# A change to a kernel

A Trainium2 kernel in raw Bass. Each change is traced through the code before it is run; then its result is given, and at the end why.

## The inputs

From the reference program:

~~~python
kernel_name = 'mk_prb_d2_jaxref_r8_8b8ce5'
~~~

The reference program's inputs, by name, type and shape:

~~~text
L0_attn_x: float32 [8, 512, 128]
L0_attn_w_qkv: float32 [384, 128]
L0_attn_b_qkv: float32 [384]
L0_attn_w_out: float32 [128, 128]
L0_attn_b_out: float32 [128]
L0_ffn_Ws1: float32 [128, 64]
L0_ffn_Ws2: float32 [64, 128]
L0_ffn_W1: float32 [8, 128, 64]
L0_ffn_W2: float32 [8, 64, 128]
L0_ffn_Wr: float32 [128, 8]
L1_attn_w_in: float32 [384, 128]
L1_attn_w_out: float32 [128, 128]
L1_attn_beta: float32 [16, 11]
L1_ffn_gamma_light: float32 [128]
L1_ffn_wq_light: float32 [128, 512]
L1_ffn_wkv_light: float32 [128, 1024]
L1_ffn_wo_light: float32 [512, 128]
L1_ffn_q_routing_token: float32 [128]
L1_ffn_kv_routing_token: float32 [128]
L1_ffn_gamma_heavy: float32 [128]
L1_ffn_wq_heavy: float32 [128, 512]
L1_ffn_wkv_heavy: float32 [1024, 128]
L1_ffn_wo_heavy: float32 [512, 128]
~~~

## The kernel

This version passes the check below. Parts that the changes do not touch are left out, as marked.

~~~python
import math
from contextlib import ExitStack
import concourse.bass as bass
from concourse import mybir
from concourse.alu_op_type import AluOpType as ALU
ACT = mybir.ActivationFunctionType
F32 = mybir.dt.float32
BF16 = mybir.dt.bfloat16
I32 = mybir.dt.int32
AX = mybir.AxisListType
P = 128
B, S, D = 8, 512, 128
T = S // P
H0, HD0 = 16, 8
NEG = -1e30
EPS = 1e-5
Q_PART = (0, 0, 1, 1, 0, 2)
K_PART = (0, 1, 0, 1, 2, 0)
ROW_POS = HD0 * len(Q_PART)
ROW_MAX = ROW_POS + 1
ROWS = ROW_MAX + 3
class Chain:
    def __init__(self, eng, sem, turn=0, per=0):
        self.eng, self.sem, self.base, self.per, self.n = eng, sem, turn * per, per, 0
    def __call__(self, ins, held=None):
        self.n += 1
        ins.then_inc(self.sem, 1)
        self.eng.wait_ge(self.sem, self.base + self.n)
        if held is not None:
            self.eng.sem_inc(held, 1)
    def close(self):
        assert self.per in (0, self.n), (self.per, self.n)
def inv_sqrt(dve, link, v, y, t, steps=4):
    link(dve.tensor_scalar(y.bitcast(I32), v.bitcast(I32), 1, None, ALU.logical_shift_right))
    link(dve.tensor_scalar(y.bitcast(I32), y.bitcast(I32), -1.0, float(0x5F3759DF), ALU.mult, ALU.add))
    for _ in range(steps):
        link(dve.tensor_tensor(t, y, y, ALU.mult))
        link(dve.scalar_tensor_tensor(t, t, -0.5, v, ALU.mult, ALU.mult))
        link(dve.scalar_tensor_tensor(y, t, 1.5, y, ALU.add, ALU.mult))
class Mem:
    def __init__(self, nc, ctx, phase=""):
        self.nc, self.ctx, self.phase = nc, ctx, phase
    def sb(self, name, shape, dt=F32):
        return self.ctx.enter_context(self.nc.sbuf_tensor(self.phase + name, shape, dt))
    def sem(self, name):
        return self.ctx.enter_context(self.nc.semaphore(self.phase + name))
def setup(nc, g, w):
    with ExitStack() as ctx:
        m = Mem(nc, ctx)
        nat = m.sb("nat", [P, 16, P])
        loaded, w_loaded, ident_made, ident_b, turned, moved, made, beta_ld, mb = (m.sem(n) for n in (
# ... lines 52 to 54 left out
        ps = g.ps
        @block.sync
        def _(sp):
            with nc.allow_non_contiguous_dma(reason="columns of small vectors"):
# ... lines 59 to 64 left out
                for dst, src in (
# ... lines 66 to 71 left out
                    (g.bo[:], w["L0_attn_b_out"].rearrange("(a d) -> a d", a=1).to_broadcast([P, P])),
# ... lines 73 to 83 left out
                for h in range(H0):
                    sp.dma_start(betac[HD0 * h:HD0 * h + HD0, :],
                                 w["L1_attn_beta"][h:h + 1, :].to_broadcast([HD0, 11])).then_inc(beta_ld, 16)
            sp.wait_ge(loaded, 16 * n)
        @block.gpsimd
        def _(pool):
            pool.memset(g.ident[:], 1.0).then_inc(made, 1)
            pool.memset(g.maskb[:], 0.0).then_inc(made, 1)
# ... lines 92 to 94 left out
            pool.affine_select(out=g.ident[:], in_=g.ident[:], compare_op=ALU.is_equal, fill=0.0, base=0,
                               pattern=[[-1, P]], channel_multiplier=1).then_inc(ident_made, 1)
            pool.affine_select(out=g.maskb[:, 0, :], in_=g.maskb[:, 0, :], compare_op=ALU.is_ge, fill=NEG, base=0,
                               pattern=[[-1, P]], channel_multiplier=1).then_inc(made, 1)
            pool.affine_select(out=g.maskb[:, 1, :], in_=g.maskb[:, 1, :], compare_op=ALU.is_ge, fill=NEG, base=0,
                               pattern=[[1, P]], channel_multiplier=-1).then_inc(made, 1)
            pool.affine_select(out=g.blk[:], in_=g.blk[:], compare_op=ALU.is_ge, fill=0.0, base=0,
                               pattern=[[-HD0, H0], [0, HD0]], channel_multiplier=1).then_inc(made, 1)
            pool.wait_ge(made, 7)
            pool.affine_select(out=g.blk[:], in_=g.blk[:], compare_op=ALU.is_ge, fill=0.0, base=HD0 - 1,
                               pattern=[[HD0, H0], [0, HD0]], channel_multiplier=-1).then_inc(made, 1)
# ... lines 106 to 110 left out
                pool.affine_select(out=g.selm[:], in_=g.selm[:], compare_op=ALU.not_equal, fill=-1.0, base=-8 * c,
                                   pattern=[[-1, 8], [0, P]], channel_multiplier=1).then_inc(made, 1)
            pool.wait_ge(made, 13)
            pool.wait_ge(ident_made, 1)
            pool.tensor_copy(g.identb[:], g.ident[:]).then_inc(ident_b, 1)
            pool.wait_ge(made, 9)
            pool.wait_ge(ident_b, 1)
        @block.tensor
        def _(pe):
            pe.wait_ge(ident_made, 1)
            pe.wait_ge(w_loaded, 80)
            for c in range(16):
                ins = pe.transpose(ps[:, c // 4, (c % 4) * P:(c % 4 + 1) * P], nat[:, c, :], g.ident[:])
            ins.then_inc(turned, 1)
        @block.vector
        def _(dve):
            dve.wait_ge(turned, 1)
            dve.tensor_copy(g.wt[:, 0:4, :], ps[:, 0, :]).then_inc(moved, 1)
            dve.tensor_copy(g.wt[:, 4:8, :], ps[:, 1, :]).then_inc(moved, 1)
            for c in (0, 1):
                heads = ps[:, 2 + c, :].rearrange("p (h k d) -> p h k d", h=4, k=2)
                for k, dst in ((0, g.wkh), (1, g.wvh)):
                    dve.tensor_copy(dst[:, c * 256:c * 256 + 256].rearrange("p (h d) -> p h d", h=4),
                                    heads[:, :, k, :]).then_inc(moved, 1)
            dve.wait_ge(made, 9)
            dve.wait_ge(beta_ld, 16 * H0)
            for k in range(11):
# ... lines 138 to 146 stand in the diff
        st = m.sb("bn_parts", [P, T, 6])
        mv = m.sb("mean_var", [P, T, 2])
# ... lines 149 to 404 stand in the diff
        m = Mem(nc, ctx, "gt_")
        top = m.sb("top8", [P, N, 8])
        d = m.sb("gate_d", [P, 4, N])
        total = m.sb("gate_total", [P, 1])
        topped, exped, dch, counted, summed, flagged = (m.sem(n) for n in "topped exped dch counted summed flagged".split())
        block = ctx.enter_context(nc.Block())
        @block.vector
        def _(dve):
            link = Chain(dve, dch)
            for t in range(N):
                ins = dve.max(top[:, t, :], g.logits[:, t, :])
            link(ins)
            dve.tensor_tensor(d[:, 0, :], top[:, :, 1], top[:, :, 0], ALU.subtract).then_inc(topped, 1)
            dve.wait_ge(exped, 1)
            link(dve.tensor_scalar(d[:, 2, :], d[:, 1, :], 1.0, None, ALU.add))
            link(dve.reciprocal(d[:, 3, :], d[:, 2, :]))
            link(dve.tensor_scalar(d[:, 3, :], d[:, 3, :], 1.0, None, ALU.is_ge))
            link(dve.tensor_tensor(g.gate[:], g.logits[:], top[:, :, 0:1].to_broadcast([P, N, 8]), ALU.is_equal))
            link(dve.tensor_tensor(g.gate[:], g.gate[:],
                                   d[:, 3, :].rearrange("p (n a) -> p n a", a=1).to_broadcast([P, N, 8]), ALU.mult))
            dve.tensor_reduce(total[:], g.gate[:], AX.XY, ALU.add).then_inc(counted, 1)
            dve.wait_ge(summed, 1)
            dve.tensor_copy(g.any_gate[:], g.ps[:, 0, 0:1]).then_inc(flagged, 1)
            dve.wait_ge(flagged, 1)
        @block.scalar
        def _(act):
            act.wait_ge(topped, 1)
            act.activation(d[:, 1, :], d[:, 0, :], ACT.Exp).then_inc(exped, 1)
# ... lines 433 to 436 left out
def routed_experts(nc, g):
    with ExitStack() as ctx:
        m = Mem(nc, ctx, "ex_")
        ps = g.ps
# ... lines 441 to 445 left out
        (e_set, gate_copied, g_turned, gT_made, h_made, spread, relu_made, squared, gated, y_made, added) = (
            m.sem(n) for n in (
                "e_set gate_copied g_turned gT_made h_made spread relu_made squared gated y_made added").split())
        block = ctx.enter_context(nc.Block())
        @block.sync
        def _(sp):
            for turns in (added, g_turned, gated, squared, y_made):
                sp.sem_inc(turns, 1)
# ... lines 454 to 461 left out
        def _(pe):
            with pe.If(pe.value_load(g.any_gate[0:1, 0:1]) > 0):
                pe.wait_ge(e_set, 2)
                with pe.Fori(0, B) as i:
                    pe.wait_ge(gate_copied, i + 1)
                    for t in range(T):
                        ins = pe.transpose(ps[0:8, 0, t * P:(t + 1) * P], gate[:, t, :], g.ident[:])
                    ins.then_inc(g_turned, 1)
                    pe.wait_ge(gT_made, i + 1)
                    for c in range(4):
                        pe.wait_ge(squared, i * 4 + c + 1)
                        pe.matmul(ps[:, 1 + c % 2, :], lhsT=g.w1[:, 2 * c:2 * c + 2, :],
                                  rhs=g.xnT_all[:, bass.ds(i * S, S)], start=True, stop=True).then_inc(h_made, 1)
# ... lines 475 to 485 left out
        def _(act):
            with act.If(act.value_load(g.any_gate[0:1, 0:1]) > 0):
                with act.Fori(0, B) as i:
                    act.wait_ge(g_turned, i + 2)
                    act.copy(gT[:], ps[0:8, 0, :]).then_inc(gT_made, 1)
                    for c in range(4):
                        act.wait_ge(h_made, i * 4 + c + 1)
                        act.wait_ge(gated, i * 4 + 1)
                        act.activation(r[:, c, :], ps[:, 1 + c % 2, :], ACT.Relu).then_inc(relu_made, 1)
        @block.vector
        def _(dve):
            with dve.If(dve.value_load(g.any_gate[0:1, 0:1]) > 0):
                with dve.Fori(0, B) as i:
# ... lines 499 to 508 left out
                    x_b = g.xs[:, bass.ds(i * T, T), :]
                    dve.tensor_tensor(x_b, ps[:, 5, :].rearrange("p (t d) -> p t d", t=T), x_b, ALU.add).then_inc(added, 1)
                dve.wait_ge(added, B + 1)
def layer1(nc, g):
    HL, HDL = 8, 64
    with ExitStack() as ctx:
        m = Mem(nc, ctx, "l1_")
        ps = g.ps
        st = m.sb("bn_parts", [P, T, 6])
        mv = m.sb("mean_var", [P, T, 2])
        sm = m.sb("small", [P, 8, T])
        xn = m.sb("xn", [P, T, P])
        xr_now = m.sb("xr_now", [P, T, P])
        sq = m.sb("squares", [P, P])
        xnT = m.sb("xnT", [P, S])
# ... lines 524 to 534 left out
        mx = m.sb("mx", [P, 8])
        mrest = m.sb("mrest", [P, 8])
        mpart = m.sb("mpart", [P, 3, 8], BF16)
        mT = m.sb("mT", [24, P], BF16)
        PT = m.sb("PT", [P, 2, S])
        rsum = m.sb("rsum", [P, 2, 4])
        o = m.sb("o", [P, 4, 2, HDL])
        oT = m.sb("oT", [P, 4, P])
# ... lines 543 to 581 left out
        def _(pe):
            pe.wait_ge(ones_set, 3)
            with pe.Fori(0, B) as i:
# ... lines 585 to 630 left out
                for w in range(T):
                    u = i * T + w
                    tok = slice(w * P, (w + 1) * P)
                    for h in range(HL):
                        c, par = divmod(h, 2)
                        rows = slice(64 * par, 64 * par + 64)
# ... lines 637 to 644 left out
                    for h in range(HL):
                        c, par = divmod(h, 2)
                        rows = slice(64 * par, 64 * par + 64)
# ... lines 648 to 711 left out
        def _(dve):
            dve.wait_ge(ones_set, 3)
            with dve.Fori(0, B) as i:
                link = Chain(dve, dch, i, 76)
                x_b = g.xs[:, bass.ds(i * T, T), :]
# ... lines 717 to 755 left out
                for t in range(T):
                    bank = (0, 1, 6, 7)[t]
# ... lines 758 to 765 left out
                for w in range(T):
# ... lines 767 to 774 left out
                    O = ps[:, 4:6, 0:4 * (HDL + 1)].rearrange("p b (c d) -> p b c d", c=4)
# ... lines 776 to 785 left out
KEEP = (256, 128)
# ... lines 787 to 790 left out
ROUTES = 2 * B
def routing(nc, g):
    with ExitStack() as ctx:
        m = Mem(nc, ctx, "rt_")
        ps = g.ps
# ... lines 796 to 798 left out
        part = m.sb("part", [P, 1])
# ... lines 800 to 856 left out
        def _(dve):
# ... lines 858 to 899 left out
            for k in range(KEEP[0] // 8):
                rows = slice(0, ROUTES) if k < KEEP[1] // 8 else slice(0, B)
# ... lines 902 to 914 left out
def heavy(nc, g, out):
    HL, HDL = 8, 64
    NK, NQ = KEEP
    KT = NK // P
    with ExitStack() as ctx:
        m = Mem(nc, ctx, "hv_")
        ps = g.ps
# ... lines 922 to 928 left out
        mx = m.sb("mx", [P, 8])
        mrest = m.sb("mrest", [P, 8])
        mpart = m.sb("mpart", [P, 3, 8], BF16)
        mT = m.sb("mT", [24, P], BF16)
        PT = m.sb("PT", [P, 2, KT, S])
        rsum = m.sb("rsum", [P, 2, 4])
        o = m.sb("o", [P, 4, 2, HDL])
        oT = m.sb("oT", [P, 4, P])
# ... lines 937 to 954 left out
        def _(pe):
            with pe.Fori(0, B) as i:
# ... lines 957 to 984 left out
                for h in range(HL):
                    c, par = divmod(h, 2)
                    rows = slice(64 * par, 64 * par + 64)
# ... lines 988 to 993 left out
                for j in range(KT):
                    for h in range(HL):
                        c, par = divmod(h, 2)
                        rows = slice(64 * par, 64 * par + 64)
# ... lines 998 to 1085 left out
        self.ps = ctx.enter_context(nc.psum_tensor("ps", [P, 8, 512], F32))
        self.xs = m.sb("xs", [P, B * T, P])
        self.ident = m.sb("ident", [P, P])
        self.identb = m.sb("identb", [P, P], BF16)
        self.maskb = m.sb("maskb", [P, 2, P], BF16)
# ... lines 1091 to 1095 left out
        self.wt = m.sb("wt", [P, 8, P])
        self.wkh, self.wvh = m.sb("wkh", [P, 512]), m.sb("wvh", [P, 512])
        self.ws1, self.ws2, self.wr = m.sb("ws1", [P, 64]), m.sb("ws2", [64, P]), m.sb("wr", [P, 8])
        self.w1, self.w2 = m.sb("w1", [P, 8, 64]), m.sb("w2", [P, 4, P])
        self.bqkv, self.bv, self.bo = m.sb("bqkv", [P, 3]), m.sb("bv", [P, P]), m.sb("bo", [P, P])
# ... lines 1101 to 1103 left out
        self.logits = m.sb("logits", [P, B * T, 8])
        self.gate = m.sb("gate", [P, B * T, 8])
        self.any_gate = m.sb("any_gate", [P, 1], I32)
        self.xnT_all = m.sb("kept_x", [P, B * S])
# ... lines 1108 to 1140 left out
~~~

## The check

Each version is built for the chip and then run in the instruction-level simulator with its race detector on. The run must end, and the outputs must be finite and agree with the reference within bounds. A version can fail by a data race, a semaphore race, a deadlock, NaN or inf, wrong values, a read of memory that it has not written, or a refusal by the build. The simulator fills memory that was never written with NaN and refuses most reads of bytes that still belong to an earlier tile. The race detector takes semaphore waits and drains, with what follows from them, as order. Queue order serves between TensorE's matmuls and transposes, except in the row-tile case below; on another engine it does not order a compute instruction's write after an earlier compute instruction's read, whatever the distance. It also counts as data races, when nothing orders them, two engines on one PSUM bank and 32-partition quadrant, reads included; two matmuls from different row tiles of one tiling mode into one bank and quadrant; and two Pool instructions in which different Q7 cores both read or both write the same 16 partitions, the cores being counted from each operand's start partition. A wait on an engine's compute instruction covers its earlier compute instructions. Most reads of SBUF or PSUM bytes last written under another tensor's name are refused, padding included.

## Change 1, to the kernel above

~~~diff
--- before.py
+++ after.py
@@ -138,9 +138,36 @@
                 dve.tensor_scalar(g.mbeta[:, k, :], g.blk[:], betac[:, k:k + 1], None, ALU.mult).then_inc(mb, 1)
             dve.wait_ge(mb, 11)
             dve.wait_ge(moved, 6)
+PRIME = 3
+def upto(b, per, n):
+    value = b * per + n + PRIME
+    return max(value, 1) if isinstance(value, int) else value
+MAX_UNITS = [(3, (h,)) for h in range(4)] + [(2, (h,)) for h in range(4)] + [(1, (0, 1)), (1, (2, 3)), (0, (0, 1, 2, 3))]
+GROUPS = H0 // 4
+N_MAX = GROUPS * len(MAX_UNITS)
+EXP_UNITS = [(grp, kt, pair) for grp in range(GROUPS) for kt in range(T) for pair in range(2)]
+N_EXP = len(EXP_UNITS)
+def l0_plan(p2, p1, front):
+    at = {}
+    def put(u, *step):
+        at.setdefault(u, []).append(step)
+    if p1:
+        put(1, "v"), put(3, "hidden"), put(5, "logits")
+        for k in range(N_MAX):
+            put(3 + k * 29 / N_MAX, "max", k)
+        for grp in range(GROUPS):
+            put(3 + ((grp + 1) * len(MAX_UNITS) + 1) * 29 / N_MAX, "minus_max", grp)
+    if front:
+        put(8.1, "norm"), put(9.6, "turn"), put(12.1, "project", 0), put(14.1, "project", 1), put(36, "lay_out")
+    if p2:
+        for u in range(N_EXP):
+            put(u, "scores", u)
+            put(u + 2.01, "weigh", u)
+        for grp in range(GROUPS):
+            put(8 * grp + 11.2, "turn_out", grp)
+        put(44, "out_turn"), put(45, "out_project")
+    return [step for u in sorted(at) for step in at[u]]
 def layer0(nc, g, w):
-    PAIRS = H0 // 2
-    UNITS = T * PAIRS
     with ExitStack() as ctx:
         m = Mem(nc, ctx, "l0_")
         ps = g.ps
@@ -149,256 +176,337 @@
         rstd = m.sb("rstd", [P, 3, T])
         xn = m.sb("xn", [P, T, P])
         xnT = m.sb("xnT", [P, S])
-        full = m.sb("full", [P, 2, S])
-        rest = m.sb("rest", [P, 2, S])
+        full = m.sb("full", [P, S])
+        rest = m.sb("rest", [P, S])
         part = m.sb("part", [P, 2, 3, S], BF16)
-        qS = m.sb("qS", [ROWS, H0, S], BF16)
-        kS = m.sb("kS", [ROWS, H0, S], BF16)
+        qS = [m.sb(f"qS{a}", [ROWS, H0, S], BF16) for a in range(2)]
+        kS = [m.sb(f"kS{a}", [ROWS, H0, S], BF16) for a in range(2)]
         pos = m.sb("pos", [1, S], BF16)
-        va = m.sb("va", [P, T, H0, HD0 + 1])
+        va = [m.sb(f"va{a}", [P, T, H0, 32]) for a in range(2)]
         bq = m.sb("bq", [P, 1])
         hr = m.sb("hr", [64, S])
-        h2 = m.sb("h2", [64, S])
-        mx = m.sb("mx", [P, T, H0])
-        mrest = m.sb("mrest", [P, T, H0])
-        mpart = m.sb("mpart", [P, T, 3, H0], BF16)
-        mT = m.sb("mT", [3 * H0, S], BF16)
+        h2 = [m.sb(f"h2{a}", [64, S]) for a in range(2)]
+        mx = m.sb("mx", [P, T, 4])
+        mrest = m.sb("mrest", [P, T, 4])
+        mpart = m.sb("mpart", [P, T, 3, 4], BF16)
+        mT = m.sb("mT", [12, S], BF16)
         PT = m.sb("PT", [P, 2, 2, S])
-        rsum = m.sb("rsum", [P, T, H0])
+        OT = m.sb("OT", [P, S])
+        rsum = m.sb("rsum", [P, T, 4])
         o = m.sb("o", [P, T, P])
         oT = m.sb("oT", [P, S])
-        (x_seen, xn_made, turned, xnT_made, qk_proj, v_proj, h_proj, evac, split, laid, mlaid, v_made, relu, squared,
-         scored, maxed, m_made, m_turned, mT_made, st_made, exped, pv_done, o_made, o_turned, oT_made, acc_made, x_made,
-         x_bias, dch, pch, rows_set, pos_laid, bq_made, stored,
-         l_proj, xnT_kept, dve_held, pool_held, pe_held, sp_held) = (m.sem(n) for n in (
-            "x_seen xn_made turned xnT_made qk_proj v_proj h_proj evac split laid mlaid v_made relu squared "
-            "scored maxed m_made m_turned mT_made st_made exped pv_done o_made o_turned oT_made acc_made x_made "
-            "x_bias dch pch rows_set pos_laid bq_made stored l_proj xnT_kept dve_held pool_held pe_held sp_held").split())
+        (xn_made, turned, xnT_made, qk_proj, full_made, rest_made, second_made, split, stored, laid,
+         v_proj, v_made, h_proj, relu, squared, l_proj, l_made, scored, maxed, m_made, m_turned, mT_made, mlaid,
+         st_made, exped, pv_done, OT_made, OT_turned, o_made, o_turned, oT_made, acc_made, x_made, x_bias, xnT_kept) = loop_sems = tuple(
+            m.sem(n) for n in (
+                "xn_made turned xnT_made qk_proj full_made rest_made second_made split stored laid "
+                "v_proj v_made h_proj relu squared l_proj l_made scored maxed m_made m_turned mT_made mlaid "
+                "st_made exped pv_done OT_made OT_turned o_made o_turned oT_made acc_made x_made x_bias xnT_kept").split())
+        rows_set, pos_laid, bq_made, primed, dch_pre, dch, dch_post, held = (
+            m.sem(n) for n in "rows_set pos_laid bq_made primed dch_pre dch dch_post held".split())
+        BANK_M, BANK_O = 7, 6
         by_feature = nc.dram_tensor("by_feature", [2, 3, P, S], BF16).ap()
-        BANK_T, BANK_V, BANK_H, BANK_O = 7, 2, 3, 6
+        LOADS = 2 * len(Q_PART)
+        EMPTIED = {"v": (v_made, 1), "hidden": (relu, 1), "logits": (l_made, 1), "minus_max": (mT_made, GROUPS),
+                   "turn": (xnT_made, 1), "project": (full_made, 2), "turn_out": (o_made, GROUPS),
+                   "out_turn": (oT_made, 1), "out_project": (x_made, 1)}
+        AHEAD = {"v": 1, "hidden": 1, "logits": 1, "max": 1, "minus_max": 1, "norm": 2, "turn": 2, "project": 2, "lay_out": 2,
+                 "scores": 0, "weigh": 0, "turn_out": 0, "out_turn": 0, "out_project": 0}
         block = ctx.enter_context(nc.Block())
+        def plan_at(i, k):
+            return isinstance(i, int) and i == k
+        def turns(eng, turn):
+            turn(-2, l0_plan(False, False, True), 0)
+            turn(-1, l0_plan(False, True, True), 1)
+            with eng.Fori(0, (B - 2) // 2) as j:
+                turn(j * 2, l0_plan(True, True, True), 0, j)
+                turn(j * 2 + 1, l0_plan(True, True, True), 1, j)
+            turn(B - 2, l0_plan(True, True, False), 0)
+            turn(B - 1, l0_plan(True, False, False), 1)
         @block.sync
         def _(sp):
-            for turns in (acc_made, l_proj, mlaid, pv_done, split, squared, stored, x_made, xnT_kept):
-                sp.sem_inc(turns, 1)
-            sp.wait_ge(rows_set, 3)
-            sp.dma_start(kS[ROW_POS:ROW_POS + 1, :, :], pos[:].rearrange("p (a s) -> p a s", a=1).to_broadcast([1, H0, S])).then_inc(pos_laid, 16)
-            sp.wait_ge(pos_laid, 16)
-            with sp.Fori(0, B) as i:
-                for side, rows, parts in ((0, qS, Q_PART), (1, kS, K_PART)):
-                    sp.wait_ge(split, i * 2 + side + 2)
-                    sp.dma_start(by_feature[side].rearrange("c p s -> p c s"), part[:, side, :, :]).then_inc(stored, 16)
-                    sp.wait_ge(stored, i * 32 + side * 16 + 16 + 1)
-                    sp.sem_inc(sp_held, 1)
-                    sp.wait_ge(pv_done, i * UNITS + 1)
-                    for r, c in enumerate(parts):
-                        sp.dma_start(rows[HD0 * r:HD0 * r + HD0, :, :],
-                                     by_feature[side, c].rearrange("(h d) s -> d h s", d=HD0)).then_inc(laid, 16)
-                sp.wait_ge(mT_made, i + 1)
-                for c in range(3):
-                    sp.dma_start(qS[ROW_MAX + c:ROW_MAX + c + 1, :, :], mT[c * H0:(c + 1) * H0, :]).then_inc(mlaid, 16)
-            sp.wait_ge(mlaid, 48 * B + 1)
+            for s in loop_sems:
+                sp.sem_inc(s, PRIME)
+            sp.wait_ge(rows_set, 7)
+            for a in range(2):
+                sp.dma_start(kS[a][ROW_POS:ROW_POS + 1, :, :],
+                             pos[:].rearrange("p (a s) -> p a s", a=1).to_broadcast([1, H0, S])).then_inc(pos_laid, 16)
+            def turn(i, plan, a, j=None):
+                for name, *idx in plan:
+                    b = i + AHEAD[name]
+                    n = idx[0] if idx else 0
+                    if name == "minus_max":
+                        sp.wait_ge(mT_made, upto(b, GROUPS, n + 1))
+                        sp.dma_start(qS[1 - a][ROW_MAX:ROW_MAX + 3, 4 * n:4 * n + 4, :], mT[:]).then_inc(mlaid, 16)
+                    elif name == "project":
+                        sp.wait_ge(split, upto(b, 2, n + 1))
+                        sp.dma_start(by_feature[n].rearrange("c p s -> p c s"), part[:, n, :, :]).then_inc(stored, 16)
+                    elif name == "lay_out":
+                        sp.wait_ge(stored, upto(b, 32, 32))
+                        sp.sem_inc(held, 1)
+                        sp.wait_ge(st_made, upto(b - 2, N_EXP, N_EXP) if j is not None else 1)
+                        for rows, side, parts in ((qS[a], 0, Q_PART), (kS[a], 1, K_PART)):
+                            for r, c in enumerate(parts):
+                                sp.dma_start(rows[HD0 * r:HD0 * r + HD0, :, :],
+                                             by_feature[side, c].rearrange("(h d) s -> d h s", d=HD0)).then_inc(laid, 16)
+            turns(sp, turn)
+            sp.wait_ge(mlaid, upto(B, 16 * GROUPS, 0))
         @block.gpsimd
         def _(pool):
-            pool.memset(kS[:], -1.0).then_inc(rows_set, 1)
-            pool.memset(qS[:], 1.0).then_inc(rows_set, 1)
+            for a in range(2):
+                pool.memset(kS[a][:], -1.0).then_inc(rows_set, 1)
+                pool.memset(qS[a][:], 1.0).then_inc(rows_set, 1)
+                pool.memset(va[a][:, :, :, HD0:32], 0.0).then_inc(rows_set, 1)
             pool.iota(pos[:], pattern=[[1, S]], base=-S // 2, channel_multiplier=0,
                       allow_small_or_imprecise_dtypes=True).then_inc(rows_set, 1)
-            with pool.Fori(0, B) as i:
-                link = Chain(pool, pch, i, 8)
-                for side in range(2):
-                    pool.wait_ge(evac, i * 2 + side + 1)
-                    pool.wait_ge(stored, i * 32 + 1)
-                    pool.sem_inc(pool_held, 1)
-                    f, r, p3 = full[:, side, :], rest[:, side, :], part[:, side]
-                    link(pool.tensor_copy(p3[:, 0, :], f), pool_held)
-                    link(pool.tensor_tensor(r, f, p3[:, 0, :], ALU.subtract), pool_held)
-                    link(pool.tensor_copy(p3[:, 1, :], r), pool_held)
-                    link(pool.tensor_tensor(p3[:, 2, :], r, p3[:, 1, :], ALU.subtract))
-                    pool.sem_inc(split, 1)
-                pool.wait_ge(xnT_made, i + 1)
-                pool.sem_inc(pool_held, 1)
-                pool.tensor_copy(g.xnT_all[:, bass.ds(i * S, S)], xnT[:]).then_inc(xnT_kept, 1)
-                pool.wait_ge(relu, i + 1)
-                pool.wait_ge(acc_made, i + 1)
-                pool.tensor_tensor(h2[:], hr[:], hr[:], ALU.mult).then_inc(squared, 1)
-                pool.wait_ge(xn_made, i + 1)
-                x_b = g.xs[:, bass.ds(i * T, T), :]
-                pool.tensor_tensor(x_b, x_b, g.bo[:].rearrange("p (a d) -> p a d", a=1).to_broadcast([P, T, P]),
-                                   ALU.add).then_inc(x_bias, 1)
-                link.close()
+            pool.wait_ge(rows_set, 7)
+            for a in range(2):
+                pool.memset(va[a][:, :, :, HD0:HD0 + 1], 1.0).then_inc(rows_set, 1)
+            def turn(i, plan, a, j=None):
+                for name, *idx in plan:
+                    b = i + AHEAD[name]
+                    n = idx[0] if idx else 0
+                    if name == "hidden":
+                        pool.wait_ge(relu, upto(b, 1, 1))
+                        pool.wait_ge(acc_made, upto(b - 1, 1, 0))
+                        pool.tensor_tensor(h2[1 - a][:], hr[:], hr[:], ALU.mult).then_inc(squared, 1)
+                    elif name == "norm":
+                        pool.wait_ge(xn_made, upto(b, 1, 1))
+                        x_b = g.xs[:, bass.ds(b * T, T), :]
+                        pool.tensor_tensor(x_b, x_b, g.bo[:].rearrange("p (a d) -> p a d", a=1).to_broadcast([P, T, P]),
+                                           ALU.add).then_inc(x_bias, 1)
+                    elif name == "turn":
+                        pool.wait_ge(xnT_made, upto(b, 1, 1))
+                        pool.sem_inc(held, 1)
+                        pool.tensor_copy(g.xnT_all[:, bass.ds(b * S, S)], xnT[:]).then_inc(xnT_kept, 1)
+            turns(pool, turn)
         @block.tensor
         def _(pe):
-            pe.wait_ge(pos_laid, 16)
-            def front(i):
-                pe.wait_ge(xn_made, i + 1)
-                pe.wait_ge(x_made, i + 1)
-                for t in range(T):
-                    ins = pe.transpose(ps[:, BANK_T, t * P:(t + 1) * P], xn[:, t, :], g.ident[:])
-                ins.then_inc(turned, 1)
-                pe.wait_ge(xnT_made, i + 1)
-                for c in range(2):
-                    pe.matmul(ps[:, c, :], lhsT=g.wt[:, c, :], rhs=xnT[:], start=True, stop=True).then_inc(qk_proj, 1)
-                for t in range(T):
-                    ins = pe.matmul(ps[:, BANK_V, t * P:(t + 1) * P], lhsT=xnT[:, t * P:(t + 1) * P], rhs=g.wt[:, 2, :],
-                                    start=True, stop=True)
-                ins.then_inc(v_proj, 1)
-                pe.matmul(ps[0:64, BANK_H, :], lhsT=g.ws1[:], rhs=xnT[:], start=True, stop=True).then_inc(h_proj, 1)
-                for t in range(T):
-                    ins = pe.matmul(ps[:, 4, t * 8:(t + 1) * 8], lhsT=xnT[:, t * P:(t + 1) * P], rhs=g.wr[:],
-                                    start=True, stop=True)
-                ins.then_inc(l_proj, 1)
-            def scores(i, u):
-                qt, h = divmod(u, H0)
-                n = (qt + 1) * P
-                if u == 0:
-                    pe.wait_ge(evac, i * 2 + 2)
-                    pe.wait_ge(laid, (i + 1) * (16 * 2 * len(Q_PART)))
-                pe.wait_ge(maxed, i * (T * H0) + u + 1)
-                pe.matmul(ps[:, u % 2, 0:n], lhsT=qS[0:ROW_MAX, h, qt * P:(qt + 1) * P], rhs=kS[0:ROW_MAX, h, 0:n],
-                          start=True, stop=False)
-                pe.matmul(ps[:, u % 2, n - P:n], lhsT=g.identb[:], rhs=g.maskb[:, 0, :],
-                          start=False, stop=True).then_inc(scored, 1)
-            def turned_scores(i, u):
-                qt, pair = divmod(u, PAIRS)
-                if u == 0:
-                    pe.wait_ge(mlaid, (i + 1) * 48 + 1)
-                    pe.wait_ge(v_made, i + 1)
-                    pe.wait_ge(relu, i + 1)
-                pe.wait_ge(exped, i * UNITS + u + 1)
-                for j in range(2):
-                    h = 2 * pair + j
-                    for kt in range(qt + 1):
-                        out = ps[:, 2 + 2 * (u % 2) + j, kt * P:(kt + 1) * P]
-                        ins = pe.matmul(out, lhsT=kS[:, h, kt * P:(kt + 1) * P], rhs=qS[:, h, qt * P:(qt + 1) * P],
-                                        start=True, stop=kt < qt)
-                    ins = pe.matmul(out, lhsT=g.identb[:], rhs=g.maskb[:, 1, :], start=False, stop=True)
-                ins.then_inc(st_made, 1)
-            def weigh(i, u):
-                qt, pair = divmod(u, PAIRS)
-                pe.wait_ge(exped, i * UNITS + u + 3)
-                if pair == 0:
-                    pe.wait_ge(o_made, i * T + qt + 1)
-                for j in range(2):
-                    h = 2 * pair + j
-                    c = h * (HD0 + 1)
-                    for kt in range(qt + 1):
-                        ins = pe.matmul(ps[:, BANK_O, c:c + HD0 + 1], lhsT=PT[:, u % 2, j, kt * P:(kt + 1) * P],
-                                        rhs=va[:, kt, h, :], start=kt == 0, stop=kt == qt)
-                ins.then_inc(pv_done, 1)
-            def tail(i):
-                pe.wait_ge(o_made, i * T + T + 1)
-                for t in range(T):
-                    ins = pe.transpose(ps[:, BANK_T, t * P:(t + 1) * P], o[:, t, :], g.ident[:])
-                ins.then_inc(o_turned, 1)
-                pe.wait_ge(oT_made, i + 1)
-                pe.wait_ge(squared, i + 2)
-                for t in range(T):
-                    out = ps[:, BANK_T, t * P:(t + 1) * P]
-                    pe.matmul(out, lhsT=oT[:, t * P:(t + 1) * P], rhs=g.wt[:, 3, :], start=True, stop=False)
-                    ins = pe.matmul(out, lhsT=h2[:, t * P:(t + 1) * P], rhs=g.ws2[:], start=False, stop=True)
-                ins.then_inc(acc_made, 1)
-            with pe.Fori(0, B) as i:
-                front(i)
-                for u in range(T * H0):
-                    scores(i, u)
-                pe.wait_ge(m_made, i + 1)
-                pe.sem_inc(pe_held, 1)
-                for t in range(T):
-                    ins = pe.transpose(ps[:, BANK_T, :].bitcast(BF16)[0:3 * H0, t * P:(t + 1) * P],
-                                       mpart[:, t, :, :], g.identb[:])
-                ins.then_inc(m_turned, 1)
-                turned_scores(i, 0)
-                for u in range(UNITS):
-                    if u + 1 < UNITS:
-                        turned_scores(i, u + 1)
-                    weigh(i, u)
-                tail(i)
+            pe.wait_ge(pos_laid, 32)
+            pe.wait_ge(rows_set, 9)
+            def turn(i, plan, a, j=None):
+                before = [("project", 0, 1)] if plan_at(i, -1) else [] if plan_at(i, -2) else [
+                    ("minus_max", i, GROUPS - 1), ("out_project", i - 1, 0)]
+                for name, *idx in plan:
+                    b = i + AHEAD[name]
+                    n = idx[0] if idx else 0
+                    if name in EMPTIED:
+                        for last, of, k in before:
+                            sem, per = EMPTIED[last]
+                            pe.wait_ge(sem, upto(of, per, k + 1))
+                        before = [(name, b, n)]
+                    if name == "turn":
+                        pe.wait_ge(xn_made, upto(b, 1, 1))
+                        for t in range(T):
+                            ins = pe.transpose(ps[:, BANK_M, t * P:(t + 1) * P], xn[:, t, :], g.ident[:])
+                        ins.then_inc(turned, 1)
+                    elif name == "project":
+                        pe.wait_ge(xnT_made, upto(b, 1, 1))
+                        pe.matmul(ps[:, BANK_M, :], lhsT=g.wt[:, n, :], rhs=xnT[:], start=True, stop=True).then_inc(qk_proj, 1)
+                    elif name == "v":
+                        for t in range(T):
+                            ins = pe.matmul(ps[:, BANK_M, t * P:(t + 1) * P], lhsT=xnT[:, t * P:(t + 1) * P], rhs=g.wt[:, 2, :],
+                                            start=True, stop=True)
+                        ins.then_inc(v_proj, 1)
+                    elif name == "hidden":
+                        pe.matmul(ps[0:64, BANK_M, :], lhsT=g.ws1[:], rhs=xnT[:], start=True, stop=True).then_inc(h_proj, 1)
+                    elif name == "logits":
+                        for t in range(T):
+                            ins = pe.matmul(ps[:, BANK_M, t * 8:(t + 1) * 8], lhsT=xnT[:, t * P:(t + 1) * P], rhs=g.wr[:],
+                                            start=True, stop=True)
+                        ins.then_inc(l_proj, 1)
+                    elif name == "max":
+                        grp, u = divmod(n, len(MAX_UNITS))
+                        qt, heads = MAX_UNITS[u]
+                        N = (qt + 1) * P
+                        if n == 0:
+                            pe.wait_ge(laid, upto(b, 16 * LOADS, 16 * LOADS))
+                        pe.wait_ge(maxed, upto(b, N_MAX, n - 1))
+                        q, k = qS[1 - a], kS[1 - a]
+                        for x, hh in enumerate(heads):
+                            h = 4 * grp + hh
+                            pe.matmul(ps[:, n % 2, x * N:(x + 1) * N], lhsT=q[0:ROW_MAX, h, qt * P:(qt + 1) * P],
+                                      rhs=k[0:ROW_MAX, h, 0:N], start=True, stop=False)
+                            ins = pe.matmul(ps[:, n % 2, (x + 1) * N - P:(x + 1) * N], lhsT=g.identb[:], rhs=g.maskb[:, 0, :],
+                                            start=False, stop=True)
+                        ins.then_inc(scored, 1)
+                    elif name == "minus_max":
+                        pe.wait_ge(m_made, upto(b, GROUPS, n + 1))
+                        for t in range(T):
+                            ins = pe.transpose(ps[:, BANK_M, :].bitcast(BF16)[0:12, t * P:(t + 1) * P], mpart[:, t, :, :],
+                                               g.identb[:])
+                        ins.then_inc(m_turned, 1)
+                    elif name == "scores":
+                        grp, kt, pair = EXP_UNITS[n]
+                        if kt == 0 and pair == 0:
+                            pe.wait_ge(mlaid, upto(b, 16 * GROUPS, 16 * (grp + 1)))
+                        pe.wait_ge(exped, upto(b, N_EXP, n - 1))
+                        N = (T - kt) * P
+                        for x in range(2):
+                            h = 4 * grp + 2 * pair + x
+                            bank = 2 + 2 * (n % 2) + x
+                            pe.matmul(ps[:, bank, 0:N], lhsT=kS[a][:, h, kt * P:(kt + 1) * P], rhs=qS[a][:, h, kt * P:S],
+                                      start=True, stop=False)
+                            ins = pe.matmul(ps[:, bank, 0:P], lhsT=g.identb[:], rhs=g.maskb[:, 1, :], start=False, stop=True)
+                        ins.then_inc(st_made, 1)
+                    elif name == "weigh":
+                        grp, kt, pair = EXP_UNITS[n]
+                        pe.wait_ge(exped, upto(b, N_EXP, n + 1))
+                        if n == 0:
+                            pe.wait_ge(v_made, upto(b, 1, 1))
+                        if kt == 0 and pair == 0:
+                            pe.wait_ge(OT_made, upto(b, GROUPS, grp))
+                        N = (T - kt) * P
+                        for x in range(2):
+                            h = 4 * grp + 2 * pair + x
+                            q0 = 32 * (2 * pair + x)
+                            ins = pe.matmul(ps[q0:q0 + 32, BANK_O, kt * P:S], lhsT=va[a][:, kt, h, :],
+                                            rhs=PT[:, n % 2, x, 0:N], start=kt == 0, stop=kt == T - 1)
+                        ins.then_inc(pv_done, 1)
+                    elif name == "turn_out":
+                        pe.wait_ge(OT_made, upto(b, GROUPS, n + 1))
+                        for t in range(T):
+                            ins = pe.transpose(ps[:, BANK_M, t * P:(t + 1) * P], OT[:, t * P:(t + 1) * P], g.ident[:])
+                        ins.then_inc(OT_turned, 1)
+                    elif name == "out_turn":
+                        pe.wait_ge(o_made, upto(b, GROUPS, GROUPS))
+                        for t in range(T):
+                            ins = pe.transpose(ps[:, BANK_M, t * P:(t + 1) * P], o[:, t, :], g.ident[:])
+                        ins.then_inc(o_turned, 1)
+                    elif name == "out_project":
+                        pe.wait_ge(oT_made, upto(b, 1, 1))
+                        pe.wait_ge(squared, upto(b, 1, 1))
+                        for t in range(T):
+                            out = ps[:, BANK_M, t * P:(t + 1) * P]
+                            pe.matmul(out, lhsT=oT[:, t * P:(t + 1) * P], rhs=g.wt[:, 3, :], start=True, stop=False)
+                            ins = pe.matmul(out, lhsT=h2[a][:, t * P:(t + 1) * P], rhs=g.ws2[:], start=False, stop=True)
+                        ins.then_inc(acc_made, 1)
+            turns(pe, turn)
         @block.scalar
         def _(act):
             act.mul(bq[:], g.bqkv[:, 0:1], HD0 ** -0.5).then_inc(bq_made, 1)
             act.wait_ge(bq_made, 1)
-            act.sem_inc(exped, 2)
-            with act.Fori(0, B) as i:
-                act.wait_ge(turned, i + 1)
-                act.wait_ge(l_proj, i + 1)
-                act.wait_ge(xnT_kept, i + 1)
-                act.copy(xnT[:], ps[:, BANK_T, :]).then_inc(xnT_made, 1)
-                act.wait_ge(qk_proj, i * 2 + 1)
-                act.wait_ge(split, i * 2 + 1)
-                act.activation(full[:, 0, :], ps[:, 0, :], ACT.Identity, bias=bq[:], scale=HD0 ** -0.5).then_inc(evac, 1)
-                act.wait_ge(qk_proj, i * 2 + 2)
-                act.activation(full[:, 1, :], ps[:, 1, :], ACT.Identity, bias=g.bqkv[:, 1:2]).then_inc(evac, 1)
-                act.wait_ge(h_proj, i + 1)
-                act.wait_ge(squared, i + 1)
-                act.activation(hr[:], ps[0:64, BANK_H, :], ACT.Relu).then_inc(relu, 1)
-                act.wait_ge(m_turned, i + 1)
-                act.wait_ge(mlaid, i * 48 + 1)
-                act.copy(mT[:], ps[:, BANK_T, :].bitcast(BF16)[0:3 * H0, 0:S]).then_inc(mT_made, 1)
-                for u in range(UNITS):
-                    n = (u // PAIRS + 1) * P
-                    act.wait_ge(st_made, i * UNITS + u + 1)
-                    if u >= 2:
-                        act.wait_ge(pv_done, i * UNITS + u )
-                    else:
-                        act.wait_ge(pv_done, i * UNITS + 1)
-                    b0 = 2 + 2 * (u % 2)
-                    act.activation(PT[:, u % 2, :, 0:n], ps[:, b0:b0 + 2, 0:n], ACT.Exp).then_inc(exped, 1)
-                act.wait_ge(o_turned, i + 1)
-                act.wait_ge(acc_made, i + 1)
-                act.copy(oT[:], ps[:, BANK_T, :]).then_inc(oT_made, 1)
+            def turn(i, plan, a, j=None):
+                for name, *idx in plan:
+                    b = i + AHEAD[name]
+                    n = idx[0] if idx else 0
+                    if name == "turn":
+                        act.wait_ge(turned, upto(b, 1, 1))
+                        act.wait_ge(l_proj, upto(b, 1, 0))
+                        act.wait_ge(xnT_kept, upto(b, 1, 0))
+                        act.copy(xnT[:], ps[:, BANK_M, :]).then_inc(xnT_made, 1)
+                    elif name == "project":
+                        act.wait_ge(qk_proj, upto(b, 2, n + 1))
+                        act.wait_ge(rest_made, upto(b, 2, n))
+                        act.wait_ge(stored, upto(b, 32, 16 * n - 16))
+                        bias, scale = (bq[:], HD0 ** -0.5) if n == 0 else (g.bqkv[:, 1:2], 1.0)
+                        act.activation(full[:], ps[:, BANK_M, :], ACT.Identity, bias=bias, scale=scale)
+                        act.activation(part[:, n, 0, :], ps[:, BANK_M, :], ACT.Identity, bias=bias, scale=scale).then_inc(full_made, 1)
+                        act.wait_ge(rest_made, upto(b, 2, n + 1))
+                        act.copy(part[:, n, 1, :], rest[:]).then_inc(second_made, 1)
+                    elif name == "hidden":
+                        act.wait_ge(h_proj, upto(b, 1, 1))
+                        act.wait_ge(squared, upto(b, 1, 0))
+                        act.activation(hr[:], ps[0:64, BANK_M, :], ACT.Relu).then_inc(relu, 1)
+                    elif name == "minus_max":
+                        act.wait_ge(m_turned, upto(b, GROUPS, n + 1))
+                        act.wait_ge(mlaid, upto(b, 16 * GROUPS, 16 * n))
+                        act.copy(mT[:], ps[:, BANK_M, :].bitcast(BF16)[0:12, 0:S]).then_inc(mT_made, 1)
+                    elif name == "scores":
+                        N = (T - EXP_UNITS[n][1]) * P
+                        act.wait_ge(st_made, upto(b, N_EXP, n + 1))
+                        act.wait_ge(pv_done, upto(b, N_EXP, n - 1))
+                        b0 = 2 + 2 * (n % 2)
+                        act.activation(PT[:, n % 2, :, 0:N], ps[:, b0:b0 + 2, 0:N], ACT.Exp).then_inc(exped, 1)
+                    elif name == "weigh" and n % 8 == 7:
+                        grp = n // 8
+                        act.wait_ge(pv_done, upto(b, N_EXP, n + 1))
+                        act.wait_ge(OT_turned, upto(b, GROUPS, grp))
+                        act.copy(OT[:], ps[:, BANK_O, :]).then_inc(OT_made, 1)
+                    elif name == "out_turn":
+                        act.wait_ge(o_turned, upto(b, 1, 1))
+                        act.wait_ge(acc_made, upto(b, 1, 0))
+                        act.copy(oT[:], ps[:, BANK_M, :]).then_inc(oT_made, 1)
+            turns(act, turn)
         @block.vector
         def _(dve):
-            dve.memset(va[:], 1.0).then_inc(x_seen, 1)
-            dve.wait_ge(x_seen, 1)
-            dve.sem_inc(maxed, 2)
-            dve.sem_inc(o_made, 1)
-            with dve.Fori(0, B) as i:
-                link = Chain(dve, dch, i, 25)
-                x_b = g.xs[:, bass.ds(i * T, T), :]
-                for t in range(T):
-                    ins = dve.bn_stats(st[:, t, :], g.xs[:, bass.ds(i * T + t, 1), :])
-                link(ins, dve_held)
-                for t in range(T):
-                    ins = dve.bn_aggr(mv[:, t, :], st[:, t, :])
-                link(ins)
-                link(dve.tensor_scalar(rstd[:, 0, :], mv[:, :, 1], EPS, None, ALU.add))
-                inv_sqrt(dve, link, rstd[:, 0, :], rstd[:, 1, :], rstd[:, 2, :])
-                for t in range(T):
-                    ins = dve.tensor_scalar(xn[:, t, :], g.xs[:, bass.ds(i * T + t, 1), :], mv[:, t, 0:1],
-                                            rstd[:, 1, t:t + 1], ALU.subtract, ALU.mult)
-                ins.then_inc(xn_made, 1)
-                dve.wait_ge(l_proj, i + 2)
-                dve.tensor_copy(g.logits[:, bass.ds(i * T, T), :], ps[:, 4, 0:T * 8].rearrange("p (t e) -> p t e", t=T))
-                dve.wait_ge(pv_done, i * UNITS + 1)
-                for t in range(T):
-                    ins = dve.tensor_tensor(va[:, t, :, 0:HD0],
-                                            ps[:, BANK_V, t * P:(t + 1) * P].rearrange("p (h d) -> p h d", h=H0),
-                                            g.bv[:].rearrange("p (h d) -> p h d", h=H0), ALU.add)
-                ins.then_inc(v_made, 1)
-                for u in range(T * H0):
-                    qt, h = divmod(u, H0)
-                    dve.wait_ge(scored, i * (T * H0) + u + 1)
-                    dve.tensor_reduce(mx[:, qt, h:h + 1], ps[:, u % 2, 0:(qt + 1) * P], AX.X, ALU.max).then_inc(maxed, 1)
-                dve.wait_ge(maxed, (i + 1) * (T * H0) + 2)
-                link(dve.tensor_copy(mpart[:, :, 0, :], mx[:]))
-                link(dve.tensor_tensor(mrest[:], mx[:], mpart[:, :, 0, :], ALU.subtract))
-                link(dve.tensor_copy(mpart[:, :, 1, :], mrest[:]))
-                link(dve.tensor_tensor(mpart[:, :, 2, :], mrest[:], mpart[:, :, 1, :], ALU.subtract))
-                dve.sem_inc(m_made, 1)
-                for qt in range(T):
-                    c = 0
-                    O = ps[:, BANK_O, c:c + H0 * (HD0 + 1)].rearrange("p (h d) -> p h d", h=H0)
-                    dve.wait_ge(pv_done, i * UNITS + (qt + 1) * PAIRS + 1)
-                    link(dve.reciprocal(rsum[:, qt, :], O[:, :, HD0]))
-                    dve.tensor_tensor(o[:, qt, :].rearrange("p (h d) -> p h d", h=H0), O[:, :, 0:HD0],
-                                      rsum[:, qt, :].rearrange("p (h a) -> p h a", a=1).to_broadcast([P, H0, HD0]),
-                                      ALU.mult).then_inc(o_made, 1)
-                dve.wait_ge(acc_made, i + 2)
-                dve.wait_ge(x_bias, i + 1)
-                dve.tensor_tensor(x_b, ps[:, BANK_T, :].rearrange("p (t d) -> p t d", t=T), x_b, ALU.add).then_inc(x_made, 1)
-                link.close()
-            dve.wait_ge(x_made, B + 1)
+            dve.wait_ge(rows_set, 9)
+            chains = {}
+            def turn(i, plan, a, j=None):
+                if j is None:
+                    link = chains.setdefault(i < 0, Chain(dve, dch_pre if i < 0 else dch_post))
+                else:
+                    link = chains.setdefault("loop", Chain(dve, dch, j, 66))
+                for name, *idx in plan:
+                    b = i + AHEAD[name]
+                    n = idx[0] if idx else 0
+                    if name == "norm":
+                        dve.wait_ge(turned, upto(b, 1, 0))
+                        for t in range(T):
+                            ins = dve.bn_stats(st[:, t, :], g.xs[:, bass.ds(b * T + t, 1), :])
+                        link(ins, held)
+                        for t in range(T):
+                            ins = dve.bn_aggr(mv[:, t, :], st[:, t, :])
+                        link(ins)
+                        link(dve.tensor_scalar(rstd[:, 0, :], mv[:, :, 1], EPS, None, ALU.add))
+                        inv_sqrt(dve, link, rstd[:, 0, :], rstd[:, 1, :], rstd[:, 2, :])
+                        for t in range(T):
+                            ins = dve.tensor_scalar(xn[:, t, :], g.xs[:, bass.ds(b * T + t, 1), :], mv[:, t, 0:1],
+                                                    rstd[:, 1, t:t + 1], ALU.subtract, ALU.mult)
+                        ins.then_inc(xn_made, 1)
+                    elif name == "project":
+                        dve.wait_ge(full_made, upto(b, 2, n + 1))
+                        dve.wait_ge(split, upto(b, 2, n))
+                        dve.tensor_tensor(rest[:], full[:], part[:, n, 0, :], ALU.subtract).then_inc(rest_made, 1)
+                        dve.wait_ge(second_made, upto(b, 2, n + 1))
+                        dve.tensor_tensor(part[:, n, 2, :], rest[:], part[:, n, 1, :], ALU.subtract).then_inc(split, 1)
+                    elif name == "v":
+                        dve.wait_ge(v_proj, upto(b, 1, 1))
+                        dve.wait_ge(pv_done, upto(b - 1, N_EXP, 0))
+                        for t in range(T):
+                            ins = dve.tensor_tensor(va[1 - a][:, t, :, 0:HD0],
+                                                    ps[:, BANK_M, t * P:(t + 1) * P].rearrange("p (h d) -> p h d", h=H0),
+                                                    g.bv[:].rearrange("p (h d) -> p h d", h=H0), ALU.add)
+                        ins.then_inc(v_made, 1)
+                    elif name == "logits":
+                        dve.wait_ge(l_proj, upto(b, 1, 1))
+                        dve.tensor_copy(g.logits[:, bass.ds(b * T, T), :],
+                                        ps[:, BANK_M, 0:T * 8].rearrange("p (t e) -> p t e", t=T)).then_inc(l_made, 1)
+                    elif name == "max":
+                        grp, u = divmod(n, len(MAX_UNITS))
+                        qt, heads = MAX_UNITS[u]
+                        if u == 0:
+                            dve.wait_ge(m_made, upto(b, GROUPS, grp))
+                        dve.wait_ge(scored, upto(b, N_MAX, n + 1))
+                        dve.tensor_reduce(mx[:, qt, heads[0]:heads[-1] + 1],
+                                          ps[:, n % 2, 0:len(heads) * (qt + 1) * P].rearrange("p (h k) -> p h k", h=len(heads)),
+                                          AX.X, ALU.max).then_inc(maxed, 1)
+                    elif name == "minus_max":
+                        dve.wait_ge(maxed, upto(b, N_MAX, (n + 1) * len(MAX_UNITS)))
+                        dve.wait_ge(m_turned, upto(b, GROUPS, n))
+                        link(dve.tensor_copy(mpart[:, :, 0, :], mx[:]))
+                        link(dve.tensor_tensor(mrest[:], mx[:], mpart[:, :, 0, :], ALU.subtract))
+                        link(dve.tensor_copy(mpart[:, :, 1, :], mrest[:]))
+                        dve.tensor_tensor(mpart[:, :, 2, :], mrest[:], mpart[:, :, 1, :], ALU.subtract).then_inc(m_made, 1)
+                    elif name == "turn_out":
+                        dve.wait_ge(OT_turned, upto(b, GROUPS, n + 1))
+                        dve.wait_ge(o_turned, upto(b, 1, 0))
+                        O = ps[:, BANK_M, :].rearrange("p (t h d) -> p t h d", t=T, h=4)
+                        link(dve.reciprocal(rsum[:], O[:, :, :, HD0]))
+                        for t in range(T):
+                            ins = dve.tensor_tensor(
+                                o[:, t, 32 * n:32 * n + 32].rearrange("p (h d) -> p h d", h=4), O[:, t, :, 0:HD0],
+                                rsum[:, t, :].rearrange("p (h a) -> p h a", a=1).to_broadcast([P, 4, HD0]), ALU.mult)
+                        ins.then_inc(o_made, 1)
+                    elif name == "out_project":
+                        dve.wait_ge(acc_made, upto(b, 1, 1))
+                        dve.wait_ge(x_bias, upto(b, 1, 1))
+                        x_b = g.xs[:, bass.ds(b * T, T), :]
+                        dve.tensor_tensor(x_b, ps[:, BANK_M, :].rearrange("p (t d) -> p t d", t=T), x_b,
+                                          ALU.add).then_inc(x_made, 1)
+            turns(dve, turn)
+            chains["loop"].close()
+            dve.wait_ge(x_made, upto(B, 1, 0))
 def gates(nc, g):
     N = B * T
     with ExitStack() as ctx:
~~~

### Trace

1. The hunks in order.
 - Helpers: `PRIME = 3`, `upto`, `MAX_UNITS`, `EXP_UNITS` and `l0_plan` are new; `PAIRS` and `UNITS` go.
 - Buffers: `full`/`rest` shrink to [P, S]; `qS`, `kS`, `va`, `h2` become pairs; `va` widens to 32; `mx`, `mrest`, `mpart`, `mT` hold one group of 4 heads; `OT` is new.
 - Semaphores: 35 primed ones plus 8. Banks: max in 0-1, scores in 2-5, weigh in 6, everything else in 7.
 - `turns`: turns -2 and -1, a loop of 3 double turns, then turns 6 and 7.
 - SP: priming, `project` stores, `lay_out` loads, `minus_max` DMAs.
 - Pool: memsets, square, bias, kept x. PE, ACT and DVE: bodies rewritten to walk the plan.

2. Space. The four `qS`/`kS` take 16*512*2 = 16 KiB each, 64 KiB in all. `va` takes 2 * 8 KiB, `PT` 8 KiB, `part` 6 KiB, and the rest about 20 KiB. That is near 115 KiB. The printed globals of size are `xs` 16 KiB, `xnT_all` 16 KiB and weights of about 12 KiB. The Trainium skill's SBUF page gives about 208 KiB usable on trn2, so the printed sizes leave wide room. The semaphores come to 43 in this phase, against 40 before.

3. Who writes the new rows first? Pool memsets `kS[a]`, `qS[a]` and the tail of `va[a]`, plus the iota: 3*2+1 = 7. It waits 7, then sets column `HD0` to 1.0, reaching 9. SP waits 7 before laying `pos`, PE waits `pos_laid` 32 and `rows_set` 9, and DVE waits 9. `qS` rows 49-51 receive the `minus_max` DMA before `scores`, by `mlaid`. All of these have writers before readers.

4. Stores share `stored`: could ACT's wait `upto(b, 32, 16 * n - 16)` be met by store 1 landing ahead of store 0? For b = 1, n = 0 it asks for 19. In the plan, ACT has passed `minus_max` 0 (position 10.9) before `project` 0 (12.1); that needs `m_turned`, and PE made it after `laid` of b = 0, which SP only issues after `stored` ≥ 35. Both stores are therefore ordered earlier, and the wait is not ambiguous.

5. Operand legality of `weigh`: lhsT [128, 32], output `ps[q0:q0+32, 6, kt*P:S]` with q0 in 0, 32, 64, 96. These are column tiles, not row tiles, and each quadrant has its own zero region, as the skill's PSUM page states. `start` at kt = 0 covers 512 columns, and later kt add to a suffix. That is sound.

6. DVE's chain count: `norm` makes 3 + 14 = 17 links, `minus_max` 3 * 4 = 12, `turn_out` 4. That is 33 per turn and 66 per pair, agreeing with `Chain(dve, dch, j, 66)`.

7. The plan's order for the max stage. `MAX_UNITS` has 4 + 4 + 2 + 1 = 11 entries, so `N_MAX` = 44. `put(3 + k * 29 / N_MAX, "max", k)` places max 0 at 3, max 10 at 9.59, max 11 at 10.25 and max 12 at 10.909. `put(3 + ((grp + 1) * len(MAX_UNITS) + 1) * 29 / N_MAX, "minus_max", grp)` places `minus_max` 0 at 3 + 12*29/44 = 10.909. That key equals max 12's, and in the list it comes after max 12 because the max loop ran first. The order on every engine is max 10, max 11, max 12, `minus_max` 0.

8. DVE's max step: `grp, u = divmod(n, len(MAX_UNITS))`, then `if u == 0: dve.wait_ge(m_made, upto(b, GROUPS, grp))`. For n = 0 in turn -1, b = -1 + `AHEAD["max"]` = 0, and the wait is 0 + 0 + 3 = 3, met by SP's priming. For n = 1 to 10 there is no such wait. For n = 11, divmod gives grp = 1, u = 0, and the wait is 0*4 + 1 + 3 = 4.

9. Who can raise `m_made` from 3 to 4? The printed increments are SP's `sem_inc(s, PRIME)`, giving 3 once, and DVE's own `dve.tensor_tensor(mpart[:, :, 2, :], ...).then_inc(m_made, 1)` in `minus_max`. The latter for group 0 stands after max 11 and max 12 on the same DVE queue. Could turn -2 have raised it? Its plan is `l0_plan(False, False, True)`, with `norm`, `turn`, `project` and `lay_out` only, so no. Could another engine raise it? PE and ACT only wait on `m_made` or its successors. DVE thus stands at `wait_ge(m_made, 4)` for an instruction queued behind that wait. The skill's architecture page gives each engine a single instruction stream of its own, so nothing passes the wait.

10. Does DVE reach that point, or does something stop earlier? In turn -2, `norm` waits `turned` 3 (primed), `xn_made` becomes 4, PE transposes, ACT copies after `l_proj` 3 and `xnT_kept` 3. `project` 0 and 1 alternate through `full_made`, `rest_made`, `second_made`, `split`: 4, 4, 4, 4, then 5 each. `lay_out` waits `stored` 35 and `st_made` 1, then issues 12 loads; `laid` reaches 195. In turn -1, `v`, `hidden` and `logits` pass bank 7 along through `v_made`, `relu`, `l_made`, and `norm` for b = 1 at 8.1 waits `turned` 4, already met. Max 0 to 10 run with PE waiting `maxed` n - 1 + 3. PE issues max 11 on `maxed` ≥ 13 and max 12 on `maxed` ≥ 14; `maxed` reaches 3 + 11 = 14, so both go. PE then sits at `m_made` ≥ 4 in `minus_max` 0, as does DVE at max 11.

11. Races met before the stop: `full` is rewritten for n = 1 only after `rest_made` ≥ 4, `rest` after `split` ≥ 4, and `hr` once. Bank 7 changes hands by `EMPTIED`, and banks 0/1 by `maxed`. Each printed access is closed by a wait.

12. Weighing: the self-wait at max 11 holds on every schedule, in turn -1, before any output is written. Nothing printed fails ahead of it. The forecast is a hang: DVE waits for its own later `m_made` increment, and PE, ACT and SP stop behind it.

Verdict before the run: it deadlocks (chance of passing: 3 in 100).

### Result

The version deadlocked.

~~~text
DeadlockException: Deadlock detected!
simulate(): machine quiescent with 17 timeline(s) still parked — deadlock:
  Core 0: DVE waits for an instruction of its own.
  The program has branches, so an instruction said to be still to come may never run.
  Core 0: DVE is stuck at I-3985 (EventSemaphore, just before kernel.py:481): l0_m_made (Sem128) is 3 and must be >= 4. DVE I-3997 (TensorTensor, kernel.py:490) would add 1, but comes 7 instructions after this wait, on the same engine; 15 more instructions would add to it.
  Core 0: PL is stuck at I-436 (RegisterAlu, just before kernel.py:272): l0_relu (Sem122) is 4 and must be >= 5. ACT I-3114 (Activation, kernel.py:410) would add 1, but comes 29 instructions after I-3055, where ACT is stuck; 2 more instructions would add to it.
  Core 0: ACT is stuck at I-3055 (EventSemaphore, just before kernel.py:414): l0_m_turned (Sem129) is 3 and mus
~~~

## Trying a fix

Steps 7 to 9 found it: DVE I-3985 holds `l0_m_made` at 3 while I-3997, its only next increment, stands behind that wait. The fault is `+ 1` in the `minus_max` key. With the single `mx`, DVE must close each group between its own last max and the next group's first.

~~~diff
--- before.py
+++ after.py
@@ -157,5 +157,5 @@
             put(3 + k * 29 / N_MAX, "max", k)
         for grp in range(GROUPS):
-            put(3 + ((grp + 1) * len(MAX_UNITS) + 1) * 29 / N_MAX, "minus_max", grp)
+            put(3 + ((grp + 1) * len(MAX_UNITS) - 0.5) * 29 / N_MAX, "minus_max", grp)
     if front:
         put(8.1, "norm"), put(9.6, "turn"), put(12.1, "project", 0), put(14.1, "project", 1), put(36, "lay_out")
~~~

The four keys become about 9.92, 17.17, 24.42 and 31.67, each between max 11(grp+1)-1 and max 11(grp+1), so every `m_made` wait follows its increment. The wait still guards `mx`. Bank 7 keeps its user order: `turn`, `minus_max` 0, `turn_out` 0, `project`. Chain counts and space do not move. The remaining risk is a fault in the loop's weighing or double buffers that the early stop hid; the printed waits there appear closed. Chance of passing: 83 in 100.

The patched version passed the check.

The run confirms that the moved key ends the deadlock and that outputs agree; the patched version was not run on a chip. DVE needs that order for the single `mx`. PE gets more than it needs: its max 11 and 12 now come behind `m_made`, so that overlap goes. An earlier DVE step of its own, with PE's transposes left late, would be another place, not run here.

## Why change 1 failed

The rule is in the code and the message: a wait cannot be met by an instruction that comes later in its own engine's in-order queue. Before the change `mx` held all 16 heads, DVE reduced the whole batch before one split into `mpart`, and its max steps had no wait on `m_made`, so no such cycle could form.

A chip would hang too (not run): VectorE's queue is strict FIFO, so nothing passes the wait there either.

The trace in hindsight. Steps 7 to 9 decided it and hold. The recounts agree: 35 + 8 semaphores, 66 links per pair, `laid` 195, and `maxed` 14 releasing PE's max 12. The message's one plus 15 further increments match the 4 + 8 + 4 "minus_max" steps that DVE emits, each with one increment of `m_made`. The result bears out step 10's claim that nothing stops earlier: Pool waits for `relu` 5, so it is already in turn 0; step 12's list of stopped engines leaves Pool out. Step 4 leans on "minus_max" 0 standing before "project" 0, which the patched version keeps at about 9.92 against 12.1. The space and chain checks of steps 2 and 6 named no fault, and the patched version leaves their lines alone.

To carry over. When a software-pipelined plan lets a stage start its next group before the previous group's consumer is issued, check for every engine that no increment which a wait needs to reach its count, directly or through another engine's wait, comes from an instruction placed later on that same engine's queue. Sort the real schedule keys, ties included.
